# Attention phase re-pipelined: probability-times-value matmuls lag two steps and are spread among the score matmuls, pass 0 peeled from every engine's loop

A Trainium2 kernel in raw Bass, reviewed for correctness before it was run.

## The reference

~~~python
import numpy as np
import jax
import jax.numpy as jnp
def _softmax(x, axis=-1):
    return jax.nn.softmax(x, axis=axis)
def _gelu(x):
    return jax.nn.gelu(x, approximate=True)
def _silu(x):
    return jax.nn.silu(x)
def _sigmoid(x):
    return jax.nn.sigmoid(x)
def _layernorm(x, axis=-1, eps=1e-05):
    m = jnp.mean(x, axis=axis, keepdims=True)
    v = jnp.var(x, axis=axis, keepdims=True)
    return (x - m) / jnp.sqrt(v + eps)
def _scatter_add(tgt, idx, src, axis=0):
    return tgt.at[idx].add(src)
def _segment_sum(src, seg, n):
    return jax.ops.segment_sum(src, seg, n)
kernel_name = 'mk_seq_postln_d1_jaxref_r8_45ca34'
def setup_inputs(seed: int=0):
    np.random.seed(seed)
    _w = jnp.asarray
    def _L0_attn_setup():
        import jax, jax.numpy as jnp
        import numpy as np
        D_MODEL = 128
        NUM_HEADS = 16
        D_HEAD = D_MODEL // NUM_HEADS
        LAMBDA_INIT = 0.8
        EPS = 1e-05
        B, N = (4, 128)
        key = jax.random.key(seed)
        ks = jax.random.split(key, 10)
        w_scale = 1.0 / np.sqrt(D_MODEL)
        d2 = 2 * D_HEAD * NUM_HEADS
        return {'X': jax.random.normal(ks[0], (B, N, D_MODEL), jnp.float32), 'Wq': jax.random.normal(ks[1], (d2, D_MODEL), jnp.float32) * w_scale, 'Wk': jax.random.normal(ks[2], (d2, D_MODEL), jnp.float32) * w_scale, 'Wv': jax.random.normal(ks[3], (d2, D_MODEL), jnp.float32) * w_scale, 'Wo': jax.random.normal(ks[4], (D_MODEL, d2), jnp.float32) * w_scale, 'lq1': jax.random.normal(ks[5], (NUM_HEADS, D_HEAD), jnp.float32), 'lk1': jax.random.normal(ks[6], (NUM_HEADS, D_HEAD), jnp.float32), 'lq2': jax.random.normal(ks[7], (NUM_HEADS, D_HEAD), jnp.float32), 'lk2': jax.random.normal(ks[8], (NUM_HEADS, D_HEAD), jnp.float32), 'rms_scale': jnp.ones((2 * D_HEAD,), jnp.float32)}
    _L0_attn_in = _L0_attn_setup()
    def _L0_ffn_setup():
        import jax, jax.numpy as jnp
        import numpy as np
        key = jax.random.key(seed)
        k0, k1, k2, k3 = jax.random.split(key, 4)
        B, S, D, F, E = (8, 256, 128, 256, 8)
        x = jax.random.normal(k0, (B, S, D), dtype=jnp.float32)
        Wg = jax.random.normal(k1, (D, E), dtype=jnp.float32) * 0.02
        W1 = jax.random.normal(k2, (E, D, F), dtype=jnp.float32) * 0.02
        W2 = jax.random.normal(k3, (E, F, D), dtype=jnp.float32) * 0.02
        return {'x': x, 'Wg': Wg, 'W1': W1, 'W2': W2}
    _L0_ffn_in = _L0_ffn_setup()
    _d = {'L0_attn_X': _L0_attn_in['X'], 'L0_attn_Wq': _L0_attn_in['Wq'], 'L0_attn_Wk': _L0_attn_in['Wk'], 'L0_attn_Wv': _L0_attn_in['Wv'], 'L0_attn_Wo': _L0_attn_in['Wo'], 'L0_attn_lq1': _L0_attn_in['lq1'], 'L0_attn_lk1': _L0_attn_in['lk1'], 'L0_attn_lq2': _L0_attn_in['lq2'], 'L0_attn_lk2': _L0_attn_in['lk2'], 'L0_attn_rms_scale': _L0_attn_in['rms_scale'], 'L0_ffn_Wg': _L0_ffn_in['Wg'], 'L0_ffn_W1': _L0_ffn_in['W1'], 'L0_ffn_W2': _L0_ffn_in['W2']}
    _x0 = _d['L0_attn_X']
    _d['L0_attn_X'] = jax.random.normal(jax.random.fold_in(jax.random.key(seed), 1), (2, 1024, 128), dtype=_x0.dtype)
    del _x0
    return _d
def reference(L0_attn_X, L0_attn_Wq, L0_attn_Wk, L0_attn_Wv, L0_attn_Wo, L0_attn_lq1, L0_attn_lk1, L0_attn_lq2, L0_attn_lk2, L0_attn_rms_scale, L0_ffn_Wg, L0_ffn_W1, L0_ffn_W2):
    def _L0_attn_ref(X, Wq, Wk, Wv, Wo, lq1, lk1, lq2, lk2, rms_scale):
        import jax, jax.numpy as jnp
        import numpy as np
        D_MODEL = 128
        NUM_HEADS = 16
        D_HEAD = D_MODEL // NUM_HEADS
        LAMBDA_INIT = 0.8
        EPS = 1e-05
        B, N = (4, 128)
        b, n, _ = X.shape
        H, dh = (NUM_HEADS, D_HEAD)
        def proj(W):
            return (X @ W.T).reshape(b, n, H, 2 * dh).transpose(0, 2, 1, 3)
        Q, K, V = (proj(Wq), proj(Wk), proj(Wv))
        Q1, Q2 = jnp.split(Q, 2, axis=-1)
        K1, K2 = jnp.split(K, 2, axis=-1)
        lam = jnp.exp(jnp.sum(lq1 * lk1, axis=-1)) - jnp.exp(jnp.sum(lq2 * lk2, axis=-1)) + LAMBDA_INIT
        lam = lam[None, :, None, None]
        scaling = 1.0 / np.sqrt(dh)
        causal = jnp.tril(jnp.ones((n, n), bool))
        A1 = jnp.where(causal, jnp.einsum('bhnd,bhmd->bhnm', Q1, K1) * scaling, -jnp.inf)
        A2 = jnp.where(causal, jnp.einsum('bhnd,bhmd->bhnm', Q2, K2) * scaling, -jnp.inf)
        attn = jax.nn.softmax(A1, axis=-1) - lam * jax.nn.softmax(A2, axis=-1)
        O = jnp.einsum('bhnm,bhmd->bhnd', attn, V)
        rms = jnp.sqrt(jnp.mean(O * O, axis=-1, keepdims=True) + EPS)
        O = O / rms * rms_scale * (1.0 - LAMBDA_INIT)
        Oc = O.transpose(0, 2, 1, 3).reshape(b, n, H * 2 * dh)
        return Oc @ Wo.T
    def _L0_ffn_ref(x, Wg, W1, W2):
        import jax, jax.numpy as jnp
        import numpy as np
        B, S, D = x.shape
        E = Wg.shape[1]
        T = B * S
        cap = max(1, T // E)
        xt = x.reshape(T, D)
        logits = xt @ Wg
        probs = jax.nn.softmax(logits, axis=-1)
        pT = probs.T
        _, top_idx = jax.lax.top_k(pT, cap)
        sel = jnp.zeros((E, T), dtype=bool).at[jnp.arange(E)[:, None], top_idx].set(True)
        masked = jnp.where(sel, pT, -jnp.inf)
        assigned = sel.any(axis=0)
        tok2exp = jnp.where(assigned, jnp.argmax(masked, axis=0), jnp.argmax(pT, axis=0))
        weights = jnp.take_along_axis(probs, tok2exp[:, None], axis=1)[:, 0]
        out = jnp.zeros_like(xt)
        for e in range(E):
            gate = jnp.where(tok2exp == e, weights, 0.0)
            h = jax.nn.gelu(xt @ W1[e], approximate=False) @ W2[e]
            out = out + gate[:, None] * h
        return out.reshape(B, S, D)
    x = L0_attn_X
    x = _layernorm(x + _L0_attn_ref(x, L0_attn_Wq, L0_attn_Wk, L0_attn_Wv, L0_attn_Wo, L0_attn_lq1, L0_attn_lk1, L0_attn_lq2, L0_attn_lk2, L0_attn_rms_scale), axis=-1)
    x = _layernorm(x + _L0_ffn_ref(x, L0_ffn_Wg, L0_ffn_W1, L0_ffn_W2), axis=-1)
    return x
_drawn_inputs = setup_inputs
def setup_inputs(seed=0):
    import zlib
    import numpy as np
    out = dict(_drawn_inputs(seed))
    spreads = {'L0_attn_rms_scale': (1.0, 0.2)}
    factors = {'L0_ffn_Wg': 8.0, 'L0_ffn_W1': 8.0, 'L0_ffn_W2': 8.0}
    for name, (base, spread) in spreads.items():
        noise = np.random.default_rng([zlib.crc32(name.encode()), seed]).standard_normal(out[name].shape)
        drawn = base * np.exp(spread * noise) if base else spread * noise
        out[name] = jnp.asarray(drawn.astype(out[name].dtype))
    for name, factor in factors.items():
        out[name] = (out[name] * factor).astype(out[name].dtype)
    return out
~~~

## The kernel before

This version passed the check below.

Parts that the change does not touch are left out, as marked.

~~~python
from contextlib import ExitStack
import concourse.bass as bass
from concourse import mybir
ALU = mybir.AluOpType
ACT = mybir.ActivationFunctionType
AX = mybir.AxisListType
F32 = mybir.dt.float32
BF16 = mybir.dt.bfloat16
I32 = mybir.dt.int32
B, N, D = 2, 1024, 128
H, DH = 16, 8
E, F = 8, 256
T = B * N
CAP = T // E
LAMBDA_INIT, EPS = 0.8, 1e-5
SCALE = float(DH) ** -0.5
P = 128
BANK = 512
NT = N // P
TT = T // P
MAPS = 4
GB = 2 * H // MAPS
G = B * GB
ROWS = 9 * DH
SROWS = ROWS + 2
NBUF = 3
NRING = 3
NSLOT = 3
UNROLL = NBUF
LOOPS = (G - 2) // UNROLL
MAX_TILES = [4, 7, 6, 5, 3, 2, 1, 0]
SPLIT_STEP = 3
M_STEP = 4
O_STEP = 2
def spans(lo, hi):
    out = []
    while lo < hi:
        end = min(hi, (lo // BANK + 1) * BANK)
        out.append((lo, end))
        lo = end
    return out
SCORE_UNITS = [[(c, a, z) for c in range(MAPS) for a, z in spans(P * j, N)] for j in range(NT)]
MAX_UNITS = [[(c, i, n, a, z) for c in range(MAPS) for n, (a, z) in enumerate(spans(0, P * (i + 1)))] for i in MAX_TILES]
LOAD_INC = 7 * 16
N_SMALL = 4 + P // (2 * DH) + 9
N_BITS = 30
def a_items(step, n):
    items = []
    if n + (1 if step <= SPLIT_STEP else 2) < G:
        items += [("max", x) for x in MAX_UNITS[step]]
    if step == M_STEP and n + 1 < G:
        items += [("shift", None)]
    return items
def b_items(step):
    items = [("score", (c, a, z)) for c in range(MAPS) for a, z in spans(P * step, N)]
    if step == O_STEP:
        items += [("out", 0), ("out", 1)]
    return items
def a_before(n, step=0):
    return FIRST_A + sum(len(a_items(s, m)) for m in range(n) for s in range(NT)) + sum(len(a_items(s, n)) for s in range(step))
B_BEFORE = [sum(len(b_items(t)) for t in range(s)) for s in range(NT + 1)]
N_B = B_BEFORE[-1]
N_A = sum(len(a_items(s, 0)) for s in range(NT))
FIRST_A = sum(map(len, MAX_UNITS)) + 1 + sum(map(len, MAX_UNITS[SPLIT_STEP + 1:]))
OUT_AT = B_BEFORE[O_STEP + 1]
assert UNROLL * N_A % NRING == 0 and UNROLL * N_B % NRING == 0 and UNROLL * NT % NSLOT == 0
def interleave(x, y):
    out, i, j = [], 0, 0
    while i < len(x) or j < len(y):
        if j >= len(y) or (i < len(x) and i * len(y) <= j * len(x)):
            out.append(x[i])
            i += 1
        else:
            out.append(y[j])
            j += 1
    return out
def build(nc, X, XT, WqT, WkT, WvT, WoT, lq1, lk1, lq2, lk2, rms, Wg, W1, W2, c_ident, c_causal, c_same, c_before, out):
    parts_dram = nc.dram_tensor("parts", (2, 3, G * MAPS * DH, N), BF16).ap()
    ctx = ExitStack()
    with ctx:
        def sb(name, shape, dt=F32):
            return ctx.enter_context(nc.sbuf_tensor(name, shape, dt))
        def sem(name):
            return ctx.enter_context(nc.semaphore(name))
# ... lines 85 to 104 left out
        HT_SLOTS = 6
        a_b = arena[:, :].bitcast(BF16)
        nq = MAPS * N
        q_op = [a_b[:, u * nq:(u + 1) * nq].rearrange("p (c n) -> p c n", c=MAPS) for u in range(NBUF)]
        k_op = [a_b[:, (NBUF + u) * nq:(NBUF + u + 1) * nq].rearrange("p (c n) -> p c n", c=MAPS) for u in range(NBUF)]
        p_at = NBUF * nq
        probs = [arena[:, p_at + s * nq:p_at + (s + 1) * nq].rearrange("p (c n) -> p c n", c=MAPS) for s in range(NSLOT)]
        pa = 2 * p_at
        part_sb = [a_b[:, pa + u * 3 * BANK:pa + (u + 1) * 3 * BANK].rearrange("p (r n) -> p r n", r=3) for u in range(16)]
        hT = [arena[:, s * 4096:(s + 1) * 4096].rearrange("p (f n) -> p f n", f=2) for s in range(HT_SLOTS)]
        rest = sb("rest", [P, 2, BANK])
        v_all = sb("v_all", [P, G, 2, NT, 2 * DH])
        v_grp = sb("v_grp", [P, NBUF, 2, NT, 32])
        oT = sb("oT", [P, N])
        o_all = sb("o_all", [P, G + 1, NT, 2, 2 * DH])
        o_tr = sb("o_tr", [P, NT, MAPS, 32])
        rinv = sb("rinv", [P, NT, MAPS])
        o_norm = sb("o_norm", [P, NT, MAPS, 2 * DH])
        o_two = sb("o_two", [P, NT, 2, 2 * DH])
        m_raw = sb("m_raw", [P, MAPS, NT, 2])
        m_neg = sb("m_neg", [P, MAPS * NT])
        m_parts = sb("m_parts", [P, 4, MAPS * NT], BF16)
        mT = sb("mT", [2 * MAPS * NT, P], BF16)
        ss = sb("ss", [P, G * NT * 2])
        stats = sb("stats", [P, TT, 6])
# ... lines 130 to 155 left out
        bank = [ctx.enter_context(nc.psum_tensor(f"bank{i}", [P, BANK], F32)) for i in range(8)]
        ring_a, ring_b, pv = bank[0:3], bank[3:6], bank[6:8]
        s_x = sem("s_x")
        s_w = sem("s_w")
# ... lines 160 to 169 left out
        s_vgrp = sem("s_vgrp")
        s_load = [sem(f"s_load{u}") for u in range(NBUF)]
        s_afill = sem("s_afill")
        s_afree = sem("s_afree")
# ... lines 174 to 176 left out
        s_mask = sem("s_mask")
        s_pfree = sem("s_pfree")
        s_ocopy = sem("s_ocopy")
        s_mchain = sem("s_mchain")
# ... lines 181 to 220 left out
        def _(sp):
# ... lines 222 to 226 left out
            small = [(lvec[:, m, :, :].rearrange("p h d -> p (h d)"),
                      v.rearrange("(a h) d -> a (h d)", a=1).partition_broadcast(P))
                     for m, v in enumerate((lq1, lk1, lq2, lk2))]
            small += [(rmscol[2 * DH * r:2 * DH * (r + 1), :], rms.rearrange("(n a) -> n a", a=1)) for r in range(P // (2 * DH))]
            small += [(ident[:, :], c_ident), (causalf[:, :], c_causal), (same[:, :], c_same), (before[:, :], c_before),
# ... lines 232 to 238 left out
            for b in range(B):
                for half in range(2):
                    for qk in range(2):
                        for t0 in (0, BANK):
                            sp.wait_ge(s_lo, u + 1)
                            for r in range(3):
                                f0 = (2 * b + half) * P
                                dst = parts_dram[qk, r, f0:f0 + P, t0:t0 + BANK]
                                sp.dma_start(dst, part_sb[u][:, r, :]).then_inc(s_stored, 16)
                            u += 1
            def load(g, buf):
                row, group, part = MAPS * N, MAPS * DH * N, G * MAPS * DH * N
                for r in range(3):
                    rows = slice(3 * r * DH, 3 * (r + 1) * DH)
                    q_src = bass.AP(parts_dram.tensor, g * group + r * part, [[0, 3], [row, DH], [1, row]])
                    k_src = bass.AP(parts_dram.tensor, g * group + 3 * part, [[part, 3], [row, DH], [1, row]])
                    sp.dma_start(q_op[buf][rows, :, :].rearrange("p c n -> p (c n)"), q_src).then_inc(s_load[buf], 16)
                    sp.dma_start(k_op[buf][rows, :, :].rearrange("p c n -> p (c n)"), k_src).then_inc(s_load[buf], 16)
                sp.dma_start(q_op[buf][ROWS:SROWS, :, :].rearrange("p c n -> p (c n)"),
                             q_op[buf][SROWS:SROWS + 2, :, :].rearrange("p c n -> p (c n)")).then_inc(s_load[buf], 16)
            def shift(n_done, buf):
                sp.wait_ge(s_afree, n_done)
                for r in range(2):
                    sp.dma_start(q_op[buf][ROWS + r:ROWS + r + 1, :, :].rearrange("a c (t q) -> a (c t) q", t=NT),
                                 mT[r * MAPS * NT:(r + 1) * MAPS * NT, :]).then_inc(s_shift, 16)
            sp.wait_ge(s_const, 1)
            sp.wait_ge(s_pool_const, 1)
            sp.wait_ge(s_stored, 48 * 16)
            load(0, 0)
            load(1, 1)
            shift(sum(map(len, MAX_UNITS)) + 1, 0)
            def body(it, u, n):
                if n + 2 < G:
                    sp.wait_ge(s_bfree, it * (UNROLL * N_B) + (u * N_B + NRING))
                    load(it * UNROLL + (u + 2), (u + 2) % NBUF)
                if n + 1 < G:
                    shift(it * (UNROLL * N_A) + (a_before(n, M_STEP + 1) - (n - u) * N_A), (u + 1) % NBUF)
            with sp.Fori(0, LOOPS) as it:
                for u in range(UNROLL):
                    body(it, u, u)
            for n in range(LOOPS * UNROLL, G):
                body(n // UNROLL, n % UNROLL, n)
            for b in range(B):
                sp.wait_ge(s_final, b + 1)
                sp.dma_start(out[b, :, :].rearrange("(t p) d -> p t d", p=P),
                             y[:, b * NT:(b + 1) * NT, :]).then_inc(s_out, 16)
            sp.wait_ge(s_out, 16 * B)
        @block.gpsimd
        def _(pool):
            nc.gpsimd.memset(arena[64:P, NBUF * nq // 2:NBUF * nq].bitcast(I32), 0x3F803F80).then_inc(s_pool_const, 1)
            pool.wait_ge(s_pool_const, 1)
            nc.gpsimd.memset(v_grp[:, :, :, :, :], 0.0).then_inc(s_pool_const, 1)
            pool.wait_ge(s_pool_const, 2)
            nc.gpsimd.memset(v_grp[:, :, :, :, 2 * DH:2 * DH + 1], 1.0).then_inc(s_pool_const, 1)
            for e in range(E):
                nc.gpsimd.memset(order[:, e:e + 1], float(E - e)).then_inc(s_pool_const, 1)
            pool.wait_ge(s_pool_const, 3)
            pool.wait_ge(s_vcopy, TT)
            nc.gpsimd.tensor_copy(v_grp[:, 0, :, :, 0:2 * DH], v_all[:, 0, :, :, :]).then_inc(s_vgrp, 1)
            pool.wait_ge(s_const, 7)
            pool.sem_inc(s_ouse, 1)
            def waited(s, value):
                pool.wait_ge(s, value)
                pool.sem_inc(s_seen, 1)
            def normalise(it, u):
                slot, chain = it * UNROLL + u, it * (UNROLL * 3)
                waited(s_rinv, it * UNROLL + (u + 1))
                nc.gpsimd.tensor_tensor(out=o_norm[:, :, :, :].rearrange("p t c d -> p (t c) d"),
                                        in0=o_tr[:, :, :, 0:2 * DH].rearrange("p t c d -> p (t c) d"),
                                        in1=rinv[:, :, :].rearrange("p t c -> p (t c)").unsqueeze(2).broadcast_to([P, NT * MAPS, 2 * DH]),
                                        op=ALU.mult).then_inc(s_ochain, 1)
                waited(s_ochain, chain + (3 * u + 1))
                pool.sem_inc(s_ouse, 1)
                lam = nlam[:, bass.ds(slot, 1), :].rearrange("p a h -> p (a h)")
                for h in range(2):
                    last = nc.gpsimd.tensor_tensor(out=o_two[:, :, h, :], in0=o_norm[:, :, 2 * h + 1, :],
                                                   in1=lam[:, h:h + 1].unsqueeze(1).broadcast_to([P, NT, 2 * DH]), op=ALU.mult)
                last.then_inc(s_ochain, 1)
                waited(s_ochain, chain + (3 * u + 2))
                nc.gpsimd.tensor_tensor(out=o_all[:, bass.ds(slot, 1), :, :, :].rearrange("p a t h d -> p (a t) h d"),
                                        in0=o_norm[:, :, 0:MAPS:2, :], in1=o_two[:, :, :, :], op=ALU.add).then_inc(s_ochain, 1)
            def body(it, u, n):
                nb = it * (UNROLL * N_B)
                for s in range(NT):
                    slot = (u * NT + s) % NSLOT
                    waited(s_bfree, nb + (NRING + u * N_B + B_BEFORE[s + 1]))
                    nc.gpsimd.affine_select(out=probs[slot][:, :, 0:P], in_=probs[slot][:, :, 0:P], compare_op=ALU.is_ge,
                                            fill=0.0, base=0, pattern=[[0, MAPS], [1, P]],
                                            channel_multiplier=-1).then_inc(s_mask, 1)
                    if s == 3:
                        normalise(it, u)
                    if s == 4 and n + 1 < G:
                        nxt = it * UNROLL + (u + 1)
                        nc.gpsimd.tensor_copy(v_grp[:, (u + 1) % NBUF, :, :, 0:2 * DH].rearrange("p h t d -> p (h t) d"),
                                              v_all[:, bass.ds(nxt, 1), :, :, :].rearrange("p a h t d -> p (a h t) d")).then_inc(s_vgrp, 1)
            with pool.Fori(0, LOOPS) as it:
                for u in range(UNROLL):
                    body(it, u, u)
            for n in range(LOOPS * UNROLL, G):
                body(n // UNROLL, n % UNROLL, n)
            normalise(G // UNROLL, G % UNROLL)
        @block.scalar
        def _(act):
            def mid(u):
                act.wait_ge(s_rest, u + 1)
                nc.scalar.activation(part_sb[u][:, 1, :], rest[:, u % 2, :], ACT.Copy).then_inc(s_mid, 1)
            for u in range(16):
                act.wait_ge(s_proj, u + 1)
                nc.scalar.activation(part_sb[u][:, 0, :], bank[u % 6][:, :], ACT.Copy).then_inc(s_hi, 1)
                if u >= 1:
                    mid(u - 1)
            mid(15)
            for t in range(TT):
                act.wait_ge(s_vproj, t + 1)
                b, i = t // NT, t % NT
                nc.scalar.activation(v_all[:, b * GB:(b + 1) * GB, :, i, :],
                                     bank[t % 6][:, 0:2 * DH * H].rearrange("p (g h d) -> p g h d", g=GB, h=2),
                                     ACT.Copy).then_inc(s_vcopy, 1)
            act.wait_ge(s_const, 5)
            nc.scalar.activation(lexp[:, :, :], lsum[:, :, :], ACT.Exp).then_inc(s_lexp, 1)
            act.sem_inc(s_bfree, NRING)
            act.sem_inc(s_ocopy, 2)
            act.wait_ge(s_stored, 48 * 16)
            def copy_out(it, u):
                act.wait_ge(s_pfree, it * (UNROLL * NT) + (NSLOT + (u + 1) * NT))
                for half in range(2):
                    nc.scalar.activation(oT[:, half * BANK:(half + 1) * BANK], pv[half][:, :], ACT.Copy).then_inc(s_ocopy, 1)
            def out_transposed(it, u, half, idx):
                act.wait_ge(s_bfill, it * (UNROLL * N_B) + (idx + 1))
                nc.scalar.activation(o_tr[:, 4 * half:4 * half + 4, :, :].rearrange("p t c d -> p (t c d)"), ring_b[idx % NRING][:, :],
                                     ACT.Copy).then_inc(s_bfree, 1)
            def body(it, u, n):
                nb, n8 = it * (UNROLL * N_B), it * (UNROLL * NT)
                for s in range(NT):
                    slot = (u * NT + s) % NSLOT
                    act.wait_ge(s_pfree, n8 + (u * NT + s + 1))
                    for k, (kind, what) in enumerate(b_items(s)):
                        idx = u * N_B + B_BEFORE[s] + k
                        if kind == "out":
                            if what == 0:
                                act.wait_ge(s_ouse, it * UNROLL + (u + 1))
                            out_transposed(it, u, what, idx)
                            continue
                        c, a, z = what
                        act.wait_ge(s_bfill, nb + (idx + 1))
                        nc.scalar.activation(probs[slot][:, c, a - P * s:z - P * s], ring_b[idx % NRING][:, 0:z - a],
                                             ACT.Exp, scale=SCALE).then_inc(s_bfree, 1)
                copy_out(it, u)
            with act.Fori(0, LOOPS) as it:
                for u in range(UNROLL):
                    body(it, u, u)
            for n in range(LOOPS * UNROLL, G):
                body(n // UNROLL, n % UNROLL, n)
            act.wait_ge(s_ouse, G + 1)
            for half in range(2):
                out_transposed(G // UNROLL, G % UNROLL, half, (G % UNROLL) * N_B + half)
            act.wait_ge(s_ms, 1)
            nc.scalar.activation(ss[:, :], ss[:, :], ACT.Sqrt).then_inc(s_rms, 1)
            for t in range(TT):
                act.wait_ge(s_oct, t + 1)
                if t >= 2:
                    act.wait_ge(s_proj_o, t - 1)
                nc.scalar.activation(ocT[:, t % 2, :, :], bank[t % 2][:, 0:2 * D].rearrange("p (a n) -> p a n", a=2),
                                     ACT.Copy).then_inc(s_octc, 1)
            act.wait_ge(s_var, 1)
            nc.scalar.activation(rstd[:, :], rstd[:, :], ACT.Sqrt).then_inc(s_std, 1)
            for q in range(4):
                act.wait_ge(s_x1t, q + 1)
                nc.scalar.activation(xT[:, q * BANK:(q + 1) * BANK], bank[q][:, :], ACT.Copy).then_inc(s_x1tc, 1)
            act.wait_ge(s_lgsub, 1)
            nc.scalar.activation(key[:, :, :], pr[:, :, :], ACT.Exp).then_inc(s_lgexp, 1)
            for e in range(E):
                for f in range(2):
                    for q in range(4):
                        i = (e * 2 + f) * 4 + q
                        act.wait_ge(s_hid, i + 1)
                        if e >= HT_SLOTS:
                            act.wait_ge(s_y, 4 * (e - HT_SLOTS + 1))
                        nc.scalar.activation(hT[e % HT_SLOTS][:, f, q * BANK:(q + 1) * BANK], bank[5 + i % 3][:, :],
                                             ACT.Gelu).then_inc(s_gelu, 1)
            for b in range(B):
                act.wait_ge(s_var2, b + 1)
                nc.scalar.activation(rstd[:, b * NT:(b + 1) * NT], rstd[:, b * NT:(b + 1) * NT], ACT.Sqrt).then_inc(s_std2, 1)
        @block.vector
        def _(dve):
            nc.vector.memset(arena[64:P, 0:NBUF * nq // 2], 0.0).then_inc(s_const, 1)
            nc.vector.memset(oT[:, :], 1.0)
            nc.vector.memset(nlam[:, 0:1, :], 1.0)
# ... lines 427 to 466 left out
            def copy_shift(idx, shifts):
                dve.wait_ge(s_shift, shifts)
                nc.vector.tensor_copy(mT[:, :], ring_a[idx % NRING][:, :].bitcast(BF16)[0:2 * MAPS * NT, 0:P]).then_inc(s_afree, 1)
            def invert_sums(it, u, b_done):
                dve.wait_ge(s_bfree, b_done)
# ... lines 472 to 474 left out
                for unit in MAX_UNITS[step]:
                    dve.wait_ge(s_afill, idx + 1)
                    take_max(unit, idx)
                    idx += 1
            split_max(idx, 0)
            dve.wait_ge(s_afill, idx + 1)
            copy_shift(idx, 0)
            idx += 1
            for step in range(SPLIT_STEP + 1, NT):
                for unit in MAX_UNITS[step]:
                    dve.wait_ge(s_afill, idx + 1)
                    take_max(unit, idx)
                    idx += 1
            def body(it, u, n):
                na = it * (UNROLL * N_A)
                a = a_before(n) - (n - u) * N_A
                for s in range(NT):
                    for kind, what in a_items(s, n):
                        dve.wait_ge(s_afill, na + (a + 1))
                        if kind == "max":
                            take_max(what, a)
                        else:
                            copy_shift(a, it * (UNROLL * 32) + 32 * (u + 1))
                        a += 1
                    if s == O_STEP:
                        invert_sums(it, u, it * (UNROLL * N_B) + (u * N_B + OUT_AT + NRING))
                    if s == SPLIT_STEP and n + 1 < G:
                        split_max(na + a, it * (UNROLL * 3) + 3 * (u + 1))
            with dve.Fori(0, LOOPS) as it:
                for u in range(UNROLL):
                    body(it, u, u)
            for n in range(LOOPS * UNROLL, G):
                body(n // UNROLL, n % UNROLL, n)
            invert_sums(G // UNROLL, G % UNROLL, G * N_B + 2 + NRING)
            chain = [0]
            def link(ins):
                chain[0] += 1
                ins.then_inc(s_dchain, 1)
                dve.wait_ge(s_dchain, chain[0])
            V = nc.vector
            dve.wait_ge(s_ochain, 3 * (G + 1))
            link(V.tensor_tensor(out=o_sq, in0=o_flat, in1=o_flat, op=ALU.mult))
            link(V.tensor_reduce(out=ss[:, :], in_=o_sq, axis=AX.X, op=ALU.add))
            V.tensor_scalar(ss[:, :], ss[:, :], 1.0 / (2 * DH), EPS, ALU.mult, ALU.add).then_inc(s_ms, 1)
            link(V.tensor_scalar(wo[:, :, :], wo[:, :, :], rmscol[:, 0:1], 1.0 - LAMBDA_INIT, ALU.mult, ALU.mult))
            dve.wait_ge(s_rms, 1)
            link(V.reciprocal(ss[:, :], ss[:, :]))
            inv_rms = ss[:, :].rearrange("p (g t h) -> p g t h", g=G, t=NT)
            for b in range(B):
                for h in range(2):
                    gs = slice(b * GB, (b + 1) * GB)
                    last = V.tensor_tensor(out=o_tok[:, b * NT:(b + 1) * NT, :, h, :].rearrange("p t g d -> p g t d"),
                                           in0=o_all[:, 1 + b * GB:1 + (b + 1) * GB, :, h, :],
                                           in1=inv_rms[:, gs, :, h].unsqueeze(3).broadcast_to([P, GB, NT, 2 * DH]), op=ALU.mult)
            last.then_inc(s_onorm, 1)
            for t in range(TT):
                dve.wait_ge(s_proj_o, t + 1)
                V.tensor_tensor(out=x_tok[:, t, :], in0=bank[2 + t % 2][:, 0:D], in1=x_tok[:, t, :], op=ALU.add).then_inc(s_x1sum, 1)
                dve.wait_ge(s_x1sum, t + 1)
                link(V.bn_stats(stats[:, t, :], x_tok[:, t, :]))
# ... lines 535 to 591 left out
            for e in range(E):
                for q in range(4):
# ... lines 594 to 596 left out
                    for t in range(4 * q, 4 * q + 4):
                        last = V.scalar_tensor_tensor(out=y[:, t, :], in0=bank[q][:, (t % 4) * D:(t % 4 + 1) * D],
                                                      scalar=gate[:, t, e:e + 1], in1=(y if e else x_tok)[:, t, :],
                                                      op0=ALU.mult, op1=ALU.add)
                    last.then_inc(s_yacc, 1)
# ... lines 602 to 611 left out
            for b in range(B):
# ... lines 613 to 616 left out
                last.then_inc(s_final, 1)
        @block.tensor
        def _(pe):
            pe.wait_ge(s_x, 16 * 5)
            u = 0
            for b in range(B):
                for half in range(2):
                    for w in (wq, wk):
                        for t0 in (0, BANK):
                            if u >= 6:
                                pe.wait_ge(s_rest, u - 5)
                            nc.tensor.matmul(bank[u % 6][:, :], w[:, half * P:(half + 1) * P],
                                             xT[:, b * N + t0:b * N + t0 + BANK], start=True, stop=True).then_inc(s_proj, 1)
                            u += 1
            for t in range(TT):
                if t < 6:
                    pe.wait_ge(s_rest, 16)
                else:
                    pe.wait_ge(s_vcopy, t - 5)
                nc.tensor.matmul(bank[t % 6][:, 0:2 * DH * H], xT[:, t * P:(t + 1) * P], wv[:, :],
                                 start=True, stop=True).then_inc(s_vproj, 1)
            def max_unit(buf, unit, idx, free):
# ... lines 639 to 642 left out
                masked = z == P * (i + 1)
                last = nc.tensor.matmul(dst[:, 0:z - a], q_op[buf][:, c, i * P:(i + 1) * P],
                                        k_op[buf][:, c, a:z], start=True, stop=not masked)
                if masked:
                    last = nc.tensor.matmul(dst[:, z - a - P:z - a], identb[:, :], causalb[:, :], start=False, stop=True)
                last.then_inc(s_afill, 1)
            def shift_unit(idx, chain, free):
                pe.wait_ge(s_mchain, chain)
                pe.wait_ge(s_afree, free)
                nc.tensor.transpose(ring_a[idx % NRING][:, :].bitcast(BF16)[:, 0:P],
                                    m_parts[:, :, :].rearrange("p r n -> p (r n)"), identb[:, :]).then_inc(s_afill, 1)
            def out_unit(half, idx, free):
                pe.wait_ge(s_bfree, free)
                for t in range(4):
                    last = nc.tensor.transpose(ring_b[idx % NRING][:, t * P:(t + 1) * P],
                                               oT[:, half * BANK + t * P:half * BANK + (t + 1) * P], ident[:, :])
                last.then_inc(s_bfill, 1)
            pe.wait_ge(s_const, 7)
            pe.wait_ge(s_vcopy, TT)
            pe.wait_ge(s_load[0], LOAD_INC)
            idx = 0
            for step in range(NT):
                for unit in MAX_UNITS[step]:
                    max_unit(0, unit, idx, idx - 2 if idx >= NRING else None)
                    idx += 1
            shift_unit(idx, 3, idx - 2)
            idx += 1
            pe.wait_ge(s_load[1], LOAD_INC)
            for step in range(SPLIT_STEP + 1, NT):
                for unit in MAX_UNITS[step]:
                    max_unit(1, unit, idx, idx - 2)
                    idx += 1
            def pv_step(it, u, s):
                n8 = it * (UNROLL * NT)
                t = u * NT + s
                if s == 0:
                    pe.wait_ge(s_vgrp, it * UNROLL + (u + 1))
                    pe.wait_ge(s_ocopy, it * (UNROLL * 2) + 2 * (u + 1))
                pe.wait_ge(s_mask, n8 + (t + 1))
                for a, z in spans(P * s, N):
                    half = a // BANK
                    for c in range(MAPS):
                        last = nc.tensor.matmul(pv[half][32 * c:32 * c + 32, a - half * BANK:z - half * BANK],
                                                v_grp[:, u % NBUF, c // 2, s, :],
                                                probs[t % NSLOT][:, c, a - P * s:z - P * s],
                                                start=s == 0, stop=s == (3 if half == 0 else 7))
                last.then_inc(s_pfree, 1)
            def body(it, u, n):
                na, nb = it * (UNROLL * N_A), it * (UNROLL * N_B)
                a, b_idx = a_before(n) - (n - u) * N_A, u * N_B
                pe.wait_ge(s_shift, it * (UNROLL * 32) + 32 * (u + 1))
                for s in range(NT):
                    if s == SPLIT_STEP + 1 and n + 2 < G:
                        pe.wait_ge(s_load[(u + 2) % NBUF], it * LOAD_INC + ((u + 2) // NBUF + 1) * LOAD_INC)
                    for kind, what in interleave(a_items(s, n), b_items(s)):
                        if kind == "score":
                            c, lo, hi = what
                            pe.wait_ge(s_bfree, nb + (b_idx + 1))
                            nc.tensor.matmul(ring_b[b_idx % NRING][:, 0:hi - lo], k_op[u % NBUF][:, c, s * P:(s + 1) * P],
                                             q_op[u % NBUF][:, c, lo:hi], start=True, stop=True).then_inc(s_bfill, 1)
                            b_idx += 1
                        elif kind == "out":
                            out_unit(what, b_idx, nb + (b_idx + 1))
                            b_idx += 1
                        elif kind == "max":
                            max_unit((u + 1 + (s > SPLIT_STEP)) % NBUF, what, a, na + (a - 2))
                            a += 1
                        else:
                            shift_unit(a, it * (UNROLL * 3) + 3 * (u + 2), na + (a - 2))
                            a += 1
                    if s >= 1:
                        pv_step(it, u, s - 1)
                pv_step(it, u, NT - 1)
            pe.sem_inc(s_pfree, NSLOT)
            with pe.Fori(0, LOOPS) as it:
                for u in range(UNROLL):
                    body(it, u, u)
            for n in range(LOOPS * UNROLL, G):
                body(n // UNROLL, n % UNROLL, n)
            pe.wait_ge(s_ocopy, 2 * (G + 1))
            for half in range(2):
                b_idx = (G % UNROLL) * N_B + half
                out_unit(half, b_idx, (G // UNROLL) * UNROLL * N_B + b_idx + 1)
            def project(t):
                pe.wait_ge(s_octc, t + 1)
                if t >= 2:
                    pe.wait_ge(s_x1sum, t - 1)
                for a in range(2):
                    last = nc.tensor.matmul(bank[2 + t % 2][:, 0:D], ocT[:, t % 2, a, :], wo[:, a, :], start=a == 0, stop=a == 1)
                last.then_inc(s_proj_o, 1)
            pe.wait_ge(s_onorm, 1)
            for t in range(TT):
                if t >= 2:
                    pe.wait_ge(s_octc, t - 1)
                for a in range(2):
                    last = nc.tensor.transpose(bank[t % 2][:, a * P:(a + 1) * P],
                                               o_tok[:, t, 4 * a:4 * a + 4, :, :].rearrange("p g h d -> p (g h d)"), ident[:, :])
                last.then_inc(s_oct, 1)
                if t >= 1:
                    project(t - 1)
            project(TT - 1)
            for q in range(4):
                pe.wait_ge(s_x1, q + 1)
                for t in range(4):
                    last = nc.tensor.transpose(bank[q][:, t * P:(t + 1) * P], x_tok[:, 4 * q + t, :], ident[:, :])
                last.then_inc(s_x1t, 1)
            for t in range(TT):
                if t % 4 == 0:
                    pe.wait_ge(s_x1tc, t // 4 + 1)
                last = nc.tensor.matmul(bank[4][:, t * E:(t + 1) * E], xT[:, t * P:(t + 1) * P], wg[:, :], start=True, stop=True)
            last.then_inc(s_logit, 1)
            def hidden(i):
                e, f, q = i // 8, i // 4 % 2, i % 4
                if i >= 3:
                    pe.wait_ge(s_gelu, i - 2)
                nc.tensor.matmul(bank[5 + i % 3][:, :], w1[:, e, f * P:(f + 1) * P], xT[:, q * BANK:(q + 1) * BANK],
                                 start=True, stop=True).then_inc(s_hid, 1)
            def expert_out(e):
                pe.wait_ge(s_gelu, 8 * (e + 1))
                for q in range(4):
                    if e >= 1:
                        pe.wait_ge(s_yacc, 4 * (e - 1) + q + 1)
                    for t in range(4):
                        for f in range(2):
                            last = nc.tensor.matmul(bank[q][:, t * D:(t + 1) * D],
                                                    hT[e % HT_SLOTS][:, f, (4 * q + t) * P:(4 * q + t + 1) * P],
                                                    w2[:, e, f, :], start=f == 0, stop=f == 1)
                    last.then_inc(s_y, 1)
            for i in range(8 * HT_SLOTS):
                hidden(i)
                if i == 4:
                    pe.wait_ge(s_prob, 1)
                    nc.tensor.transpose(bank[0][:, 0:P], pr[:, :, :].rearrange("p t e -> p (t e)"), ident[:, :]).then_inc(s_prt, 1)
                if 5 <= i < 5 + N_BITS:
                    pe.wait_ge(s_count, i - 4)
                    nc.tensor.matmul(bank[1][:, 0:1], same[:, :], cnt[:, 0:1], start=True, stop=True).then_inc(s_total, 1)
                if i == 5 + N_BITS + 1:
                    pe.wait_ge(s_tie, 1)
                    nc.tensor.matmul(bank[1][:, 8:9], same[:, :], cnt[:, 0:1], start=True, stop=True)
                    nc.tensor.matmul(bank[1][:, 16:17], before[:, :], cnt[:, 1:2], start=True, stop=True).then_inc(s_tiesum, 1)
                if i == 5 + N_BITS + 3:
                    pe.wait_ge(s_selt, 1)
                    nc.tensor.transpose(bank[2][:, 0:P], selT[:, :], ident[:, :]).then_inc(s_sel, 1)
            pe.wait_ge(s_gate, 1)
            for e in range(E):
# ... lines 788 to 791 left out
_INS = ["X", "XT", "WqT", "WkT", "WvT", "WoT", "lq1", "lk1", "lq2", "lk2", "rms", "Wg", "W1", "W2",
        "c_ident", "c_causal", "c_same", "c_before"]
def kernel(**inputs):
# ... lines 795 to 801 left out
    for n in ("WqT", "WkT"):
        arrays[n] = arrays[n].reshape(D, GB, MAPS, DH).transpose(0, 1, 3, 2).reshape(D, 2 * DH * H)
    for n in ("lq1", "lk1", "lq2", "lk2"):
        arrays[n] = inputs[f"L0_attn_{n}"]
# ... lines 806 to 816 left out
    args = [nc.dram_tensor(n, a.shape, mybir.dt.from_np(a.dtype), kind="ExternalInput").ap() for n, a in ins.items()]
    args.append(nc.dram_tensor("out", (B, N, D), F32, kind="ExternalOutput").ap())
# ... lines 819 to 821 left out
~~~

## The change

The tensor engine used to issue each step's probability-times-value matmuls as one block after the following step's scores, and to finish a pass before starting the next. This version lets them trail the scores by `LAG = 2` steps, across the pass boundary, and inserts each 512-column span at a chosen point of the step's work list, so that the exponentials and masks have more time to finish. To allow this, pass 0 is peeled on every engine, the loops run `u` from 1 to 3, and the copy of the accumulated output moves into step 1 of the next pass. The output and shift steps move later to suit.

~~~diff
--- before.py
+++ after.py
@@ -26,13 +26,15 @@
 NBUF = 3
 NRING = 3
 NSLOT = 3
 UNROLL = NBUF
-LOOPS = (G - 2) // UNROLL
-MAX_TILES = [4, 7, 6, 5, 3, 2, 1, 0]
+LOOPS = (G - 3) // UNROLL
+MAX_TILES = [5, 7, 6, 4, 3, 2, 1, 0]
 SPLIT_STEP = 3
-M_STEP = 4
-O_STEP = 2
+PV_AT = {1: [0.5], 2: [0.33, 0.67]}
+M_STEP = 5
+LAG = 2
+O_STEP = 4
 def spans(lo, hi):
     out = []
     while lo < hi:
         end = min(hi, (lo // BANK + 1) * BANK)
@@ -272,12 +274,13 @@
                     sp.wait_ge(s_bfree, it * (UNROLL * N_B) + (u * N_B + NRING))
                     load(it * UNROLL + (u + 2), (u + 2) % NBUF)
                 if n + 1 < G:
                     shift(it * (UNROLL * N_A) + (a_before(n, M_STEP + 1) - (n - u) * N_A), (u + 1) % NBUF)
+            body(0, 0, 0)
             with sp.Fori(0, LOOPS) as it:
-                for u in range(UNROLL):
+                for u in range(1, UNROLL + 1):
                     body(it, u, u)
-            for n in range(LOOPS * UNROLL, G):
+            for n in range(1 + LOOPS * UNROLL, G):
                 body(n // UNROLL, n % UNROLL, n)
             for b in range(B):
                 sp.wait_ge(s_final, b + 1)
                 sp.dma_start(out[b, :, :].rearrange("(t p) d -> p t d", p=P),
@@ -324,18 +327,19 @@
                     waited(s_bfree, nb + (NRING + u * N_B + B_BEFORE[s + 1]))
                     nc.gpsimd.affine_select(out=probs[slot][:, :, 0:P], in_=probs[slot][:, :, 0:P], compare_op=ALU.is_ge,
                                             fill=0.0, base=0, pattern=[[0, MAPS], [1, P]],
                                             channel_multiplier=-1).then_inc(s_mask, 1)
-                    if s == 3:
+                    if s == O_STEP + 1:
                         normalise(it, u)
-                    if s == 4 and n + 1 < G:
+                    if s == O_STEP + 2 and n + 1 < G:
                         nxt = it * UNROLL + (u + 1)
                         nc.gpsimd.tensor_copy(v_grp[:, (u + 1) % NBUF, :, :, 0:2 * DH].rearrange("p h t d -> p (h t) d"),
                                               v_all[:, bass.ds(nxt, 1), :, :, :].rearrange("p a h t d -> p (a h t) d")).then_inc(s_vgrp, 1)
+            body(0, 0, 0)
             with pool.Fori(0, LOOPS) as it:
-                for u in range(UNROLL):
+                for u in range(1, UNROLL + 1):
                     body(it, u, u)
-            for n in range(LOOPS * UNROLL, G):
+            for n in range(1 + LOOPS * UNROLL, G):
                 body(n // UNROLL, n % UNROLL, n)
             normalise(G // UNROLL, G % UNROLL)
         @block.scalar
         def _(act):
@@ -382,14 +386,17 @@
                         c, a, z = what
                         act.wait_ge(s_bfill, nb + (idx + 1))
                         nc.scalar.activation(probs[slot][:, c, a - P * s:z - P * s], ring_b[idx % NRING][:, 0:z - a],
                                              ACT.Exp, scale=SCALE).then_inc(s_bfree, 1)
-                copy_out(it, u)
+                    if s == LAG - 1 and u >= 1:
+                        copy_out(it, u - 1)
+            body(0, 0, 0)
             with act.Fori(0, LOOPS) as it:
-                for u in range(UNROLL):
+                for u in range(1, UNROLL + 1):
                     body(it, u, u)
-            for n in range(LOOPS * UNROLL, G):
+            for n in range(1 + LOOPS * UNROLL, G):
                 body(n // UNROLL, n % UNROLL, n)
+            copy_out((G - 1) // UNROLL, (G - 1) % UNROLL)
             act.wait_ge(s_ouse, G + 1)
             for half in range(2):
                 out_transposed(G // UNROLL, G % UNROLL, half, (G % UNROLL) * N_B + half)
             act.wait_ge(s_ms, 1)
@@ -499,12 +506,13 @@
                     if s == O_STEP:
                         invert_sums(it, u, it * (UNROLL * N_B) + (u * N_B + OUT_AT + NRING))
                     if s == SPLIT_STEP and n + 1 < G:
                         split_max(na + a, it * (UNROLL * 3) + 3 * (u + 1))
+            body(0, 0, 0)
             with dve.Fori(0, LOOPS) as it:
-                for u in range(UNROLL):
+                for u in range(1, UNROLL + 1):
                     body(it, u, u)
-            for n in range(LOOPS * UNROLL, G):
+            for n in range(1 + LOOPS * UNROLL, G):
                 body(n // UNROLL, n % UNROLL, n)
             invert_sums(G // UNROLL, G % UNROLL, G * N_B + 2 + NRING)
             chain = [0]
             def link(ins):
@@ -671,31 +679,37 @@
             for step in range(SPLIT_STEP + 1, NT):
                 for unit in MAX_UNITS[step]:
                     max_unit(1, unit, idx, idx - 2)
                     idx += 1
-            def pv_step(it, u, s):
-                n8 = it * (UNROLL * NT)
-                t = u * NT + s
+            def products(it, t, span):
+                n8, u, s = it * (UNROLL * NT), t // NT, t % NT
                 if s == 0:
                     pe.wait_ge(s_vgrp, it * UNROLL + (u + 1))
                     pe.wait_ge(s_ocopy, it * (UNROLL * 2) + 2 * (u + 1))
                 pe.wait_ge(s_mask, n8 + (t + 1))
-                for a, z in spans(P * s, N):
-                    half = a // BANK
-                    for c in range(MAPS):
-                        last = nc.tensor.matmul(pv[half][32 * c:32 * c + 32, a - half * BANK:z - half * BANK],
-                                                v_grp[:, u % NBUF, c // 2, s, :],
-                                                probs[t % NSLOT][:, c, a - P * s:z - P * s],
-                                                start=s == 0, stop=s == (3 if half == 0 else 7))
-                last.then_inc(s_pfree, 1)
+                a, z = span
+                half = a // BANK
+                for c in range(MAPS):
+                    last = nc.tensor.matmul(pv[half][32 * c:32 * c + 32, a - half * BANK:z - half * BANK],
+                                            v_grp[:, u % NBUF, c // 2, s, :],
+                                            probs[t % NSLOT][:, c, a - P * s:z - P * s],
+                                            start=s == 0, stop=s == (3 if half == 0 else 7))
+                if z == N:
+                    last.then_inc(s_pfree, 1)
             def body(it, u, n):
                 na, nb = it * (UNROLL * N_A), it * (UNROLL * N_B)
                 a, b_idx = a_before(n) - (n - u) * N_A, u * N_B
                 pe.wait_ge(s_shift, it * (UNROLL * 32) + 32 * (u + 1))
                 for s in range(NT):
                     if s == SPLIT_STEP + 1 and n + 2 < G:
                         pe.wait_ge(s_load[(u + 2) % NBUF], it * LOAD_INC + ((u + 2) // NBUF + 1) * LOAD_INC)
-                    for kind, what in interleave(a_items(s, n), b_items(s)):
+                    work = interleave(a_items(s, n), b_items(s))
+                    t = u * NT + s - LAG
+                    if t >= 0:
+                        cuts = spans(P * (t % NT), N)
+                        for k, span in reversed(list(enumerate(cuts))):
+                            work.insert(int(len(work) * PV_AT[len(cuts)][k]), ("products", span))
+                    for kind, what in work:
                         if kind == "score":
                             c, lo, hi = what
                             pe.wait_ge(s_bfree, nb + (b_idx + 1))
                             nc.tensor.matmul(ring_b[b_idx % NRING][:, 0:hi - lo], k_op[u % NBUF][:, c, s * P:(s + 1) * P],
@@ -706,20 +720,23 @@
                             b_idx += 1
                         elif kind == "max":
                             max_unit((u + 1 + (s > SPLIT_STEP)) % NBUF, what, a, na + (a - 2))
                             a += 1
+                        elif kind == "products":
+                            products(it, t, what)
                         else:
                             shift_unit(a, it * (UNROLL * 3) + 3 * (u + 2), na + (a - 2))
                             a += 1
-                    if s >= 1:
-                        pv_step(it, u, s - 1)
-                pv_step(it, u, NT - 1)
             pe.sem_inc(s_pfree, NSLOT)
+            body(0, 0, 0)
             with pe.Fori(0, LOOPS) as it:
-                for u in range(UNROLL):
+                for u in range(1, UNROLL + 1):
                     body(it, u, u)
-            for n in range(LOOPS * UNROLL, G):
+            for n in range(1 + LOOPS * UNROLL, G):
                 body(n // UNROLL, n % UNROLL, n)
+            for t in range(G * NT - LAG, G * NT):
+                for span in spans(P * (t % NT), N):
+                    products(0, t, span)
             pe.wait_ge(s_ocopy, 2 * (G + 1))
             for half in range(2):
                 b_idx = (G % UNROLL) * N_B + half
                 out_unit(half, b_idx, (G // UNROLL) * UNROLL * N_B + b_idx + 1)
~~~

## The check

The check is the build for the chip, then a run in the instruction-level simulator with its race detector on. The run must end, and the outputs must be finite and agree with the reference within bounds. The ways it can end:

A. it passes
B. a data race: two accesses to the same memory (SBUF, PSUM or DRAM) that nothing orders, a PSUM bank conflict among them
C. a semaphore race: a wait that different increments can meet, or an increment or clear that is not ordered with a wait and can change what the wait sees
D. deadlock or hang: instructions wait on each other for ever, whether the build finds the cycle, the simulator stops, or the run times out
E. NaN or inf turns up in an output or on the way
F. wrong values: finite, but they differ from the reference by more than the check allows
G. a read of memory that was never written or still holds another tile's data, or an access out of bounds
H. the build refuses the kernel: no space, an operand or instruction that the hardware rules do not allow, or a check of the builder such as low-precision accumulation
I. the chip stops the program with an error

## The review, before the run

**Constants.** `GB = 8`, `G = 16`, `LOOPS = (16 - 3) // 3 = 4`. Pass 0 is peeled, the loops cover passes 1 to 12, and `range(1 + LOOPS * UNROLL, G)` leaves 13, 14 and 15. Those are called as `body(n // UNROLL, n % UNROLL, n)`, that is (4, 1), (4, 2) and (5, 0).

**Least trusted place: pass 15, entered with `u = 0`.** A body now also finishes the previous pass, but decides whether one exists from `u`, not `n`.

- Tensor engine: `t = u * NT + s - LAG` under `if t >= 0`. At pass 15, `t` is -2 and -1 for steps 0 and 1, so the products of pass 14 steps 6 and 7 (absolute 118 and 119) are never issued.
- Scalar engine: `if s == LAG - 1 and u >= 1` skips `copy_out` of pass 14.
- The tail loop issues only products 126 and 127, so it does not repair this.

**`s_pfree` counted.** The seed is 3. Pass 0 adds 6, and passes 1 to 14 add 8 each, giving 3 + 6 + 112 = 121 on entry to pass 15.

- The scalar engine waits for `n8 + (u * NT + s + 1)` with `n8 = 120`. Step 0 needs 121 and passes. Step 1 needs 122.
- The next increment comes from the tensor engine's step 2. Before that it must issue step 1's seven score units through a three-bank ring. After three it waits on `s_bfree`, which only the blocked scalar engine raises. That is a cycle.
- Step 2 would block anyway. Its product waits for `s_ocopy` at 5 * 6 + 2 = 32. The count is 2 + 2 * 14 = 30, since the copy for pass 14 was skipped.
- GpSimd, vector and sync then starve behind them.

**Passes 0 to 14, looking for an earlier failure.**

- Probability slots: at absolute step `t` the scalar engine waits until product `t - 3` is done. The tensor engine issues that product one step earlier. Safe.
- Mask: `s_mask` at `n8 + (t + 1)` orders the affine select before the product. Of the tensor engine it needs only work already issued. Safe.
- `pv` banks 6 and 7: the step-0 product waits for `s_ocopy`. `copy_out(it, u - 1)` waits for all eight products of its pass, the last issued in step 1. No overlap and no cycle.
- Accumulation: at step 0 each span writes the whole bank on its own quadrant with `start`. Later spans add. Splitting the spans keeps the order within each bank.
- `s_pfree` rises only on the span with `z == N`. The reversed insertion keeps the 0.33 span before the 0.67 span, so the increment is last in program order.
- `oT`: the step-2 product waits for both copies, and `out` comes at step 4. Pass 0 reads the memset ones. Safe.
- `o_tr` and `rinv`: output at step 4, inversion after step 4, `normalise` at GpSimd step 5. `s_ouse` still guards the rewrite. Safe.
- `v_grp`: written at step 6 for the next pass into a buffer last read by the products of two passes earlier, the last of them issued in step 1 of the pass between. `s_vgrp` counts n + 1. Safe.
- Max tiles: 4 and 5 swap inside steps 0 to 3, so the set before `split_max` is unchanged. The shift at step 5 still follows the split, and `a_before(n, M_STEP + 1)` follows the constant.
- Buffers at `u = 3`: all indices use `% NBUF`. The load wait gives `it + 2` fills of buffer 2, which is right for group `3 * it + 5`. Ring and slot periods pass the assert.
- Build: `PV_AT` has entries for one and two spans, and the integer `it` form was already used by the old tail.

The missing products would also spoil values, but the run stops before any output is stored. No unordered access appears before the stall.

Chances: A 2%, B 3%, C 2%, D 89%, E 0.5%, F 2%, G 0.5%, H 0.5%, I 0.5%.

Forecast: D.

## The result

The version deadlocked.

~~~text
DeadlockException: Deadlock detected!
simulate(): machine quiescent with 25 timeline(s) still parked — deadlock:
  core 0 I-1888: parked on SemWait { wait: SyncWait { sync_type: semaphore, id: 122, ant_name: Some("s_pfree"), wait_mode: sem_ge_imm, wait_value: Some(122), wait_reg: None }, receive_overhead_ns: 4 }
  core 0 I-300: parked on SemWait { wait: SyncWait { sync_type: semaphore, id: 161, ant_name: Some("s_final"), wait_mode: sem_ge_imm, wait_value: Some(1), wait_reg: None }, receive_overhead_ns: 0 }
  core 0 I-3371: parked on SemWait { wait: SyncWait { sync_type: semaphore, id: 119, ant_name: Some("s_bfree"), wait_mode: sem_ge_imm, wait_value: Some(791), wait_reg: None }, receive_overhead_ns: 7 }
  core 0 I-3373: parked on DeviceAcquire { device: Engine { engine: DVE, component: WAIT_STAGE }, role: OTHER, parts: DeviceParts { mask: 65535, mode: 0 } }
  core 0 I-3375: parked on DeviceAcquire { device: Engine { engine: DVE, component: WAIT_STAGE }, role: OTHER, parts: DeviceParts { mask: 65535, mode: 0 } }
  core 0 I-3377: parked on DeviceAcquire { device: Engine { engine: DVE, component: WAIT_STAGE }, role: OTHER, parts: DeviceParts { mask: 65535, mode: 0 } }
  core 0 I-3379: parked on DeviceAcquire { device: Engine { engine: DVE, component: WAIT_STAGE }, role: OTHER, parts: DeviceParts { mask: 65535, mode: 0 } }
  core 0 I-3380: parked on DeviceAcquire { device: Engine { engine: DVE, component: WAIT_STAGE }, role: OTHER, parts: DeviceParts { mask: 65535, mode: 0 } }
  core 0 I-3382: parked on DeviceAcquire { device: Engine { engine: DVE, component: WAIT_STAGE }, role: OTHER, parts: DeviceParts { mask: 65535, mode: 0 } }
  core 0 I-6723: parked on DeviceAcquire { device: Engine { engine: PE, component: WAIT_STAGE }, role: OTHER, parts: DeviceParts { mask: 65535, mode: 0 } }
  core 0 I-6723: parked on SemWait { wait: SyncWait { sync_type: semaphore, id: 119, ant_name: Some("s_bfree"), wait_mode: sem_ge_imm, wait_value: Some(762), wait_reg: None }, receive_overhead_ns: 29 }
  core 0 I-6725: parked on DeviceAcquire { device: Engine { engine: PE, component: WAIT_STAGE }, role: OTHER, parts: DeviceParts { mask: 65535, mode: 0 } }
  core 0 I-6727: parked on DeviceAcquire { device: Engine { engine: PE, component: WAIT_STAGE }, role: OTHER, parts: DeviceParts { mask: 65535, mode: 0 } }
  core 0 I-6729: parked on DeviceAcquire { device: Engine { engine: PE, component: WAIT_STAGE }, role: OTHER, parts: DeviceParts { mask: 65535, mode: 0 } }
[cut]
~~~

## The repair

A later version passed the same check. Against the failing version:

~~~diff
--- before.py
+++ after.py
@@ -274,19 +274,19 @@
                     sp.wait_ge(s_bfree, it * (UNROLL * N_B) + (u * N_B + NRING))
                     load(it * UNROLL + (u + 2), (u + 2) % NBUF)
                 if n + 1 < G:
                     shift(it * (UNROLL * N_A) + (a_before(n, M_STEP + 1) - (n - u) * N_A), (u + 1) % NBUF)
             body(0, 0, 0)
             with sp.Fori(0, LOOPS) as it:
                 for u in range(1, UNROLL + 1):
                     body(it, u, u)
             for n in range(1 + LOOPS * UNROLL, G):
-                body(n // UNROLL, n % UNROLL, n)
+                body((n - 1) // UNROLL, (n - 1) % UNROLL + 1, n)
             for b in range(B):
                 sp.wait_ge(s_final, b + 1)
                 sp.dma_start(out[b, :, :].rearrange("(t p) d -> p t d", p=P),
                              y[:, b * NT:(b + 1) * NT, :]).then_inc(s_out, 16)
             sp.wait_ge(s_out, 16 * B)
         @block.gpsimd
         def _(pool):
             nc.gpsimd.memset(arena[64:P, NBUF * nq // 2:NBUF * nq].bitcast(I32), 0x3F803F80).then_inc(s_pool_const, 1)
             pool.wait_ge(s_pool_const, 1)
@@ -333,19 +333,19 @@
                     if s == O_STEP + 2 and n + 1 < G:
                         nxt = it * UNROLL + (u + 1)
                         nc.gpsimd.tensor_copy(v_grp[:, (u + 1) % NBUF, :, :, 0:2 * DH].rearrange("p h t d -> p (h t) d"),
                                               v_all[:, bass.ds(nxt, 1), :, :, :].rearrange("p a h t d -> p (a h t) d")).then_inc(s_vgrp, 1)
             body(0, 0, 0)
             with pool.Fori(0, LOOPS) as it:
                 for u in range(1, UNROLL + 1):
                     body(it, u, u)
             for n in range(1 + LOOPS * UNROLL, G):
-                body(n // UNROLL, n % UNROLL, n)
+                body((n - 1) // UNROLL, (n - 1) % UNROLL + 1, n)
             normalise(G // UNROLL, G % UNROLL)
         @block.scalar
         def _(act):
             def mid(u):
                 act.wait_ge(s_rest, u + 1)
                 nc.scalar.activation(part_sb[u][:, 1, :], rest[:, u % 2, :], ACT.Copy).then_inc(s_mid, 1)
             for u in range(16):
                 act.wait_ge(s_proj, u + 1)
                 nc.scalar.activation(part_sb[u][:, 0, :], bank[u % 6][:, :], ACT.Copy).then_inc(s_hi, 1)
@@ -388,19 +388,19 @@
                         nc.scalar.activation(probs[slot][:, c, a - P * s:z - P * s], ring_b[idx % NRING][:, 0:z - a],
                                              ACT.Exp, scale=SCALE).then_inc(s_bfree, 1)
                     if s == LAG - 1 and u >= 1:
                         copy_out(it, u - 1)
             body(0, 0, 0)
             with act.Fori(0, LOOPS) as it:
                 for u in range(1, UNROLL + 1):
                     body(it, u, u)
             for n in range(1 + LOOPS * UNROLL, G):
-                body(n // UNROLL, n % UNROLL, n)
+                body((n - 1) // UNROLL, (n - 1) % UNROLL + 1, n)
             copy_out((G - 1) // UNROLL, (G - 1) % UNROLL)
             act.wait_ge(s_ouse, G + 1)
             for half in range(2):
                 out_transposed(G // UNROLL, G % UNROLL, half, (G % UNROLL) * N_B + half)
             act.wait_ge(s_ms, 1)
             nc.scalar.activation(ss[:, :], ss[:, :], ACT.Sqrt).then_inc(s_rms, 1)
             for t in range(TT):
                 act.wait_ge(s_oct, t + 1)
                 if t >= 2:
@@ -506,19 +506,19 @@
                     if s == O_STEP:
                         invert_sums(it, u, it * (UNROLL * N_B) + (u * N_B + OUT_AT + NRING))
                     if s == SPLIT_STEP and n + 1 < G:
                         split_max(na + a, it * (UNROLL * 3) + 3 * (u + 1))
             body(0, 0, 0)
             with dve.Fori(0, LOOPS) as it:
                 for u in range(1, UNROLL + 1):
                     body(it, u, u)
             for n in range(1 + LOOPS * UNROLL, G):
-                body(n // UNROLL, n % UNROLL, n)
+                body((n - 1) // UNROLL, (n - 1) % UNROLL + 1, n)
             invert_sums(G // UNROLL, G % UNROLL, G * N_B + 2 + NRING)
             chain = [0]
             def link(ins):
                 chain[0] += 1
                 ins.then_inc(s_dchain, 1)
                 dve.wait_ge(s_dchain, chain[0])
             V = nc.vector
             dve.wait_ge(s_ochain, 3 * (G + 1))
             link(V.tensor_tensor(out=o_sq, in0=o_flat, in1=o_flat, op=ALU.mult))
@@ -726,19 +726,19 @@
                         else:
                             shift_unit(a, it * (UNROLL * 3) + 3 * (u + 2), na + (a - 2))
                             a += 1
             pe.sem_inc(s_pfree, NSLOT)
             body(0, 0, 0)
             with pe.Fori(0, LOOPS) as it:
                 for u in range(1, UNROLL + 1):
                     body(it, u, u)
             for n in range(1 + LOOPS * UNROLL, G):
-                body(n // UNROLL, n % UNROLL, n)
+                body((n - 1) // UNROLL, (n - 1) % UNROLL + 1, n)
             for t in range(G * NT - LAG, G * NT):
                 for span in spans(P * (t % NT), N):
                     products(0, t, span)
             pe.wait_ge(s_ocopy, 2 * (G + 1))
             for half in range(2):
                 b_idx = (G % UNROLL) * N_B + half
                 out_unit(half, b_idx, (G // UNROLL) * UNROLL * N_B + b_idx + 1)
             def project(t):
                 pe.wait_ge(s_octc, t + 1)
~~~

## Which parts matter

Each of these was run through the same check:

- the repair without its part at lines 283 to 283 (from `body(n // UNROLL, n % UNROLL, n)`) of the failing version: passed the check
- the repair without its part at lines 342 to 342 (from `body(n // UNROLL, n % UNROLL, n)`) of the failing version: passed the check
- the repair without its part at lines 515 to 515 (from `body(n // UNROLL, n % UNROLL, n)`) of the failing version: passed the check
- only the part of the repair at lines 283 to 283 (from `body(n // UNROLL, n % UNROLL, n)`) of the failing version: deadlocked, as before
- only the part of the repair at lines 342 to 342 (from `body(n // UNROLL, n % UNROLL, n)`) of the failing version: deadlocked, as before
- only the part of the repair at lines 397 to 397 (from `body(n // UNROLL, n % UNROLL, n)`) of the failing version: deadlocked, as before

## Why

**Fault.** Pass 0 was peeled and the loops run `u` from 1 to 3, but the tail still calls `body(n // UNROLL, n % UNROLL, n)`. With `G = 16` and `LOOPS = 4` the tail holds passes 13, 14 and 15, entered as (4, 1), (4, 2) and (5, 0). A body now also finishes the pass before it, and two conditions read `u` to decide whether such a pass exists. Pass 15 has a predecessor but arrives with `u = 0`.

- Tensor engine: `t = u * NT + s - LAG` gives -2 and -1 at steps 0 and 1, so `if t >= 0` drops the last two products of pass 14 (absolute 118 and 119).
- Scalar engine: `if s == LAG - 1 and u >= 1` drops the copy of pass 14's output.

**Arithmetic of the message.** `s_pfree` stands at 3 + 6 + 14 * 8 = 121 when pass 15 begins. The scalar engine waits for `n8 + (u * NT + s + 1)` with `n8 = 120`. Step 0 needs 121 and passes. Step 1 needs 122, the printed value. No `copy_out` wait can be 122, since those are 3 plus a multiple of 8.

A pass has 48 score units and 2 outputs, so `N_B = 50`. After step 0 of pass 15, `s_bfree` is 3 + 750 + 8 = 761. The tensor engine issues the first three scores of step 1 (waits 759 to 761). It stops at the fourth, which needs 762, again as printed.

**The cycle in code order.** On the scalar engine the 122 wait stands before step 1's exponentials, which are what would raise `s_bfree` to 762. On the tensor engine the 762 wait stands in step 1, before step 2's products, the last span of which makes the next increment of `s_pfree`. Each waits for something that comes later on the other.

The rest follows. The wait for 791 is 750 + `OUT_AT` 38 + 3, `invert_sums` in pass 15. GpSimd uses that same value at its step 4, but it would stop earlier, at 769 in step 1. The wait on `s_final` is the sync engine's.

**What cures it.** `body((n - 1) // UNROLL, (n - 1) % UNROLL + 1, n)` leaves passes 13 and 14 as they were and enters pass 15 as (4, 3).

- On the tensor engine `t` becomes 22 and 23 with `n8 = 96`, so products 118 and 119 are issued and `s_pfree` can reach 123.
- On the scalar engine `copy_out(4, 2)` runs. It waits for 96 + 3 + 24 = 123 and lifts `s_ocopy` from 30 to 32, the value step 2's product needs.

This restores the missing work; it does not merely silence the check.

**What does not matter.** The repair passed without its sync edit, without its GpSimd edit, and without its vector edit, each left out alone. For pass 15 the sync body is empty. In the code shown, the GpSimd and vector waits and slots come out the same for (5, 0) and (4, 3). Leaving out all three together was not run.

**What is not settled.** The scalar edit alone deadlocked, as expected while the two products are missing. The tensor edit alone, and the repair without the tensor or the scalar edit, were not run. By count the tensor edit alone would stop at step 2, with `s_ocopy` at 30 against 32. The printed list is cut, so GpSimd's parked wait is not seen.

## On a chip

Yes: it would hang there too, since, whatever the timing, each of the two counts can rise to its waited value only after the other wait has passed. The Trainium skill's "Debugging Trainium Hangs" lists unsatisfiable semaphore waits as a usual cause of a kernel hang, and says that an execute that outlives its timeout returns `NRT_TIMEOUT` or status 1204. No chip run is shown.

## The review in hindsight

The review was right in letter and place, and in its numbers but for one. The deciding step was to list the tail calls with their real arguments, "(4, 1), (4, 2) and (5, 0)", and then put `u = 0` into the two new conditions. The `s_pfree` count of 121 against 122 followed, and the tool printed exactly that wait.

There is one real slip. It says "step 1's seven score units". `spans(128, 1024)` has two spans and there are four maps, so there are eight. The argument needs only that there are more than the three ring banks, so the conclusion stands. The value at which the tensor engine would stop, 762 on `s_bfree`, was not worked out, though the same counts give it.

## What to carry to other kernels

When a loop is peeled and its index range shifted, re-derive the arguments of every call after the loop, not only the range of its `for`. An old quotient-and-remainder form can still give the right absolute counts, as it did here on the vector and GpSimd engines, and yet break any code that tests the inner index itself. When a body starts to finish its predecessor's work, call it with the real arguments of the first, the last looped and each tail pass, and check that "has a predecessor" holds in all but the first. Then count the hand-over semaphore at the entry of the last pass.
